# A change to a kernel

A Trainium2 kernel in raw Bass. Each change is traced through the code before it is run; then its result is given, and at the end why.

## The inputs

From the reference program:

~~~python
kernel_name = 'mk_conv_preact_d4_conv_nhwc768_r4_536b5c'
~~~

The reference program's inputs, by name, type and shape:

~~~text
x: float32 [1, 16, 16, 192]
L0_conv_qkv_w: float32 [192, 576]
L0_conv_qkv_b: float32 [576]
L0_conv_proj_w: float32 [192, 192]
L0_conv_proj_b: float32 [192]
L0_conv_rel_pos_h: float32 [31, 16]
L0_conv_rel_pos_w: float32 [31, 16]
L1_conv_wq: float32 [192, 192]
L1_conv_bq: float32 [192]
L1_conv_wk: float32 [192, 192]
L1_conv_bk: float32 [192]
L1_conv_wv: float32 [192, 192]
L1_conv_bv: float32 [192]
L1_conv_wo: float32 [192, 192]
L1_conv_bo: float32 [192]
L1_conv_attn_biases: float32 [12, 2]
L1_conv_ln1_g: float32 [192]
L1_conv_ln1_b: float32 [192]
L1_conv_ln3_g: float32 [192]
L1_conv_ln3_b: float32 [192]
L1_conv_w1: float32 [192, 768]
L1_conv_b1: float32 [768]
L1_conv_w2: float32 [768, 192]
L1_conv_b2: float32 [192]
L2_conv_registers: float32 [16, 192]
L2_conv_qkv_w: float32 [576, 192]
L2_conv_qkv_b: float32 [576]
L2_conv_out_w: float32 [192, 192]
L2_conv_out_b: float32 [192]
L3_conv_qkv_w: float32 [576, 192]
L3_conv_qkv_b: float32 [576]
L3_conv_proj_w: float32 [192, 192]
L3_conv_proj_b: float32 [192]
L3_conv_rel_pos_h: float32 [63, 16]
L3_conv_rel_pos_w: float32 [63, 16]
~~~

## The kernel

This version passes the check below. Parts that the changes do not touch are left out, as marked.

~~~python
from contextlib import ExitStack
import numpy as np
import concourse.bass as bass
from concourse import mybir
from concourse.alu_op_type import AluOpType as ALU
ACT = mybir.ActivationFunctionType
AX = mybir.AxisListType
F32 = mybir.dt.float32
F32R = mybir.dt.float32r
BF16 = mybir.dt.bfloat16
SIDE = 16
T = SIDE * SIDE
C = 192
CC = 96
NC = C // CC
HD = 16
NH = C // HD
HPC = CC // HD
P = 128
NG = 3
GH = 4
NPR = 6
DMA_WARM = (9, 30, 22, 20)
AHEAD = 6
NREG = 16
# ... lines 26 to 31 left out
GN_GROUP = C // 32
GN_EPS = 1e-5
LN_EPS = 1e-5
NREL = 2 * SIDE - 1
QK_SCALE = HD ** -0.5
# ... lines 37 to 52 stand in the diff
        XN = sb("XN", [CC, NC, T])
        FL = sb("FL", [CC, NC, T])
        DV = sb("DV", [CC, NC, T])
        SQ = sb("SQ", [CC, NC, T])
        EPS = sb("EPS", [P, 1])
        VE = sb("VE", [CC, T])
        Y0 = sb("Y0", [CC, T])
        YN = sb("YN", [CC, T])
        QF = sb("QF", [CC, NC, T])
        KF = sb("KF", [CC, NC, T])
        QH = sb("QH", [CC, NC, T], F32R)
# ... lines 64 to 75 stand in the diff
        VR = sb("VR", [P, NH, 32])
        PR = sb("PR", [P, NPR, 2 * T])
        PG = [sb(f"PG{i}", [P, T]) for i in range(2)]
        NM = [sb(f"NM{i}", [P, 2, P], F32R) for i in range(2)]
        MT = [sb(f"MT{i}", [P, T], F32R) for i in range(2)]
        U = [sb(f"U{i}", [P, T]) for i in range(2)]
        LD = [sb(f"LD{i}", [P, T]) for i in range(2)]
        RD = [sb(f"RD{i}", [P, T]) for i in range(2)]
        O = [sb(f"O{i}", [P, T]) for i in range(NG)]
        STAT = sb("STAT", [CC, NC, 6])
# ... lines 86 to 92 stand in the diff
        W1 = sb("W1", [CC, NC, FF])
# ... lines 94 to 101 stand in the diff
        HOT = sb("HOT", [P, T])
        MASK = sb("MASK", [P, T])
        BSEL = sb("BSEL", [P, P])
        PCOL = sb("PCOL", [P, 3])
        ABT = sb("ABT", [P, 2, NH])
        ABH = sb("ABH", [P, 2, NH], F32R)
        ABL = sb("ABL", [P, 2, NH])
        ABS = sb("ABS", [P, 3, NH])
        REGT = sb("REGT", [CC, NC, P])
        KRF = sb("KRF", [CC, NC, NREG])
        KRH = sb("KRH", [CC, NC, NREG], F32R)
        KRL = sb("KRL", [CC, NC, NREG], F32R)
# ... lines 114 to 116 left out
        IDR = sb("IDR", [P, P], F32R)
        SELM = sb("SELM", [P, GH, P], F32R)
        SELR = sb("SELR", [P, GH, 32])
        RINGS = [[ps(f"RING{r}{i}", [P, 512]) for i in range(2)] for r in range(2)]
        PA = ps("PA", [P, 512])
        PB = ps("PB", [P, 512])
# ... lines 123 to 132 stand in the diff
                found.append(("e", l, h))
            if l == 1:
                found += [("f", l, m) for m in range(FM // 2)]
# ... lines 136 to 155 stand in the diff
                 ("b1", B1, "b1"), ("wo2", WO[2], "wo2"), ("w3", WQKV[3], "w3"), ("wo3", WO[3], "wo3")]
        names = [f"{name} loaded" for name, _, _ in loads]
        names += ["ident", "backgrounds", "warm", "keys zero", "act chain", "dve chain", "pool chain", "hot rows",
                  "zero rows", "kr psum", "kr f", "kr parts", "kr stack", "vr psum", "vr", "ab cols",
# ... lines 160 to 174 stand in the diff
        signals |= {name: {1: 0} for name in ("kr f", "vr", "hid")}
        names += [name for name in signals if name not in names]
        sems = {name: ctx.enter_context(nc.semaphore(name.replace(" ", "_"))) for name in names}
        def sem(name):
            return sems[name]
        def upto(name, l, count):
            return sems[name], sum(c for k, c in signals[name].items() if k < l) + count
        def loaded(eng, *what):
            for name in what:
                eng.wait_ge(sem(f"{name} loaded"), 16)
        def vec(name, i):
            return VECS[:, VEC[name] + i:VEC[name] + i + 1]
        block = ctx.enter_context(nc.Block())
        @block.sync
        def _(sync):
            def load(wanted):
                for name, tile, src in wanted:
                    dst = tile[:, :, :] if len(tile.shape) == 3 else tile[:, :]
# ... lines 193 to 198 left out
        def _(pool):
# ... lines 200 to 207 left out
            for col in (slice(0, KEY0), slice(REG1, KW)):
                g.memset(KS[:, :, col].bitcast(F32), 0.0).then_inc(sem("keys zero"), 1)
            pool.wait_ge(sem("keys zero"), 2)
            loaded(pool, "vecs")
# ... lines 212 to 227 stand in the diff
                .then_inc(sem("hot rows"), 16)
            for stack in (KS[48:64, :, KEY0:REG1], QS[0][48:64, :, :], QS[1][48:64, :, :]):
                pool.dma_start(stack, a["zeros"]).then_inc(sem("zero rows"), 16)
            def move(l, signal, src, row, done):
                pool.wait_ge(*upto(signal, l, signals[signal][l]))
                stack = KS[row:row + HD, :, KEY0:REG1] if done == "k stack" else QS[l % 2][row:row + HD, :, :]
                pool.dma_start(stack, src[:, :, :]).then_inc(sem(done), 16)
            for l in range(LAYERS):
                if l == 2:
# ... lines 237 to 268 stand in the diff
        def _(act):
            n = [0]
            def link(ins):
                n[0] += 1
                ins.then_inc(sem("act chain"), 1)
                act.wait_ge(sem("act chain"), n[0])
            A = nc.scalar.activation
# ... lines 276 to 281 stand in the diff
                act.wait_ge(*upto("ve", l, 1))
                link(A(GT[:, 1, :], GT[:, 0, :], ACT.Ln))
                A(GT[:, 2, :], GT[:, 1, :], ACT.Exp, scale=-0.5).then_inc(sem("y0"), 1)
            def layer_norm(t):
                for i in range(NC):
                    act.wait_ge(*upto("dev", t, i + 1))
                    A(SQ[:, i, :], DV[:, i, :], ACT.Square).then_inc(sem("sq"), 1)
                act.wait_ge(*upto("ln var psum", t, 1))
                A(Y0[:, :], PB[0:CC, 0:T], ACT.Ln, bias=EPS[0:CC, :]).then_inc(sem("ln ln"), 1)
                act.wait_ge(*upto("ln ln", t, 1))
                A(Y0[:, :], Y0[:, :], ACT.Exp, scale=-0.5).then_inc(sem("ln y0"), 1)
                g, b = ("ln1g", "ln1b") if t == 1 else ("ln3g", "ln3b")
                for i in range(NC):
                    act.wait_ge(*upto("ln t", t, i + 1))
# ... lines 296 to 325 stand in the diff
                    act.wait_ge(*upto("scores", l, GH * (g - 1)))
                A(MT[g % 2][:, :], PA[:, 0:T], ACT.Copy).then_inc(sem("mt"), 1)
            def probs(l, h):
                act.wait_ge(*upto("scores", l, h + 1))
                if h >= NPR:
                    act.wait_ge(*upto("pv", l, h - NPR + 1))
                A(PR[:, h % NPR, :], slot("e", l, h)[:, :], ACT.Exp).then_inc(sem("probs"), 1)
            def reg_probs(l, g):
                act.wait_ge(*upto("reg psum", l, g + 1))
                if g >= 2:
                    act.wait_ge(*upto("pv", l, GH * (g - 1)))
                A(PG[g % 2][:, :], slot("r", l, g)[:, 0:T], ACT.Exp).then_inc(sem("reg probs"), 1)
            def recip(l, g):
# ... lines 339 to 341 left out
                link(A(LD[g % 2][:, :], PC[g % 2][:, T:2 * T], ACT.Ln))
                A(RD[g % 2][:, :], LD[g % 2][:, :], ACT.Exp, scale=-1.0).then_inc(sem("rd"), 1)
            act.preload_act_table_set("natural_log_exp_and_others")
            for l in range(LAYERS):
                rsqrt_gn(l)
# ... lines 347 to 353 stand in the diff
                    act.wait_ge(sem("kr psum"), 1)
                    for i in range(NC):
                        A(KRF[:, i, :], slot("kr", 0, 0)[0:CC, i * NREG:(i + 1) * NREG], ACT.Identity,
                          bias=vec("bk2", i)).then_inc(sem("kr f"), 1)
# ... lines 358 to 376 left out
                            .then_inc(sem("hid"), 1)
                    act.preload_act_table_set("natural_log_exp_and_others")
        @block.vector
        def _(dve):
            n = [0]
            def link(ins):
                n[0] += 1
                ins.then_inc(sem("dve chain"), 1)
                dve.wait_ge(sem("dve chain"), n[0])
            V = nc.vector
            def selectors():
                dve.wait_ge(sem("ident"), 1)
                V.tensor_copy(IDR[:, :], IDF[:, :]).then_inc(sem("idr"), 1)
                V.tensor_copy(SELM[:, :, :], IDF[:, 0:GH, None].to_broadcast([P, GH, P])).then_inc(sem("sels"), 1)
            def reg_selector():
                dve.wait_ge(sem("backgrounds"), 1)
# ... lines 393 to 405 stand in the diff
                link(V.scalar_tensor_tensor(out=ABS[r, 0:2], in0=ABL[r], scalar=PCOL[r, 1:2], in1=ABS[r, 0:2],
                                            op0=ALU.mult, op1=ALU.add))
                V.tensor_tensor(ABS[r, 2], ABS[r, 0], ABS[r, 1], ALU.subtract).then_inc(sem("ab cols"), 1)
            def group_norm(l, dst):
                for i in range(NC):
                    V.bn_stats(STAT[:, i, :], X[:, i, :]).then_inc(sem("channel stats"), 1)
                for i in range(NC):
                    dve.wait_ge(*upto("channel stats", l, i + 1))
                    V.bn_aggr(MS[:, i, :], STAT[:, i, :]).then_inc(sem("channel means"), 1)
                for i in range(NC):
                    dve.wait_ge(*upto("channel means", l, i + 1))
                    V.scalar_tensor_tensor(out=MS[:, i, 1:2], in0=MS[:, i, 0:1], scalar=MS[:, i, 0:1],
                                           in1=MS[:, i, 1:2], op0=ALU.mult, op1=ALU.add)\
                        .then_inc(sem("stats"), 1)
# ... lines 420 to 423 left out
                                       op0=ALU.add, op1=ALU.subtract).then_inc(sem("ve"), 1)
# ... lines 425 to 432 left out
                                    ALU.subtract, ALU.mult).then_inc(sem("xn"), 1)
# ... lines 434 to 449 left out
            def hi_lo(src, hi, lo, src_ready, hi_signal, hi_ready, lo_signal):
                dve.wait_ge(*src_ready)
                V.tensor_copy(hi, src).then_inc(sem(hi_signal), 1)
                dve.wait_ge(*hi_ready)
                V.tensor_tensor(lo, src, hi.bitcast(F32), ALU.subtract).then_inc(sem(lo_signal), 1)
            def rotate(l, dst, plain, swapped, b, bp, ready, done):
# ... lines 456 to 465 left out
                V.tensor_tensor(dst[:, :, :], RF[0][:, :, :], RF[1][:, :, :], ALU.add).then_inc(sem(done), 1)
            def queries_keys(l):
                if l == 1:
                    loaded(dve, "rope")
                    rotate(l, QF, PA, PC[0], "bq1", "bqp", "q psum", "qf")
                    hi_lo(QF[:, :, :], QH[:, :, :], QL[:, :, :], upto("qf", 1, 1), "qh", upto("qh", 1, 1), "ql")
# ... lines 472 to 484 stand in the diff
                                               scalar=vec(f"bk{l}", i), in1=KH[:, i, :].bitcast(F32), op0=ALU.add,
                                               op1=ALU.subtract).then_inc(sem("kl"), 1)
                dve.wait_ge(*upto("v psum", l, 1))
                if l == 0:
                    dve.wait_ge(sem("backgrounds"), 2)
                    loaded(dve, "vb")
                for c in range(2):
                    V.tensor_tensor(VX[:, c, :, 0:HD],
                                    slot("v", l, 0)[:, c * C:(c + 1) * C].rearrange("p (h d) -> p h d", h=NH),
# ... lines 494 to 505 stand in the diff
                    dve.wait_ge(*upto("mt psum", l, g - 1))
                dve.wait_ge(*upto("max psum", l, h + 1))
                n_keys = WINDOW if l == 2 else T
                V.tensor_reduce(NM[g % 2][:, :, h % GH],
                                slot("m", l, h)[:, 0:2 * n_keys].rearrange("p (q k) -> p q k", q=2),
                                AX.X, ALU.max, negate=True).then_inc(sem("max"), 1)
            def unnormalised(l, g):
                dve.wait_ge(*upto("pv", l, GH * (g + 1)))
                if g >= 2:
                    dve.wait_ge(*upto("o", l, g - 1))
                V.tensor_copy(U[g % 2][:, :], PC[g % 2][:, 0:T]).then_inc(sem("u"), 1)
            def normalised(l, g):
# ... lines 518 to 522 left out
                V.tensor_tensor(O[g][:, :], LD[g % 2][:, :], U[g % 2][:, :], ALU.mult).then_inc(sem("o"), 1)
            def registers():
                hi_lo(KRF[:, :, :], KRH[:, :, :], KRL[:, :, :], (sem("kr f"), NC), "kr parts", (sem("kr parts"), 1),
                      "kr parts")
# ... lines 527 to 533 stand in the diff
                    V.tensor_scalar(VR[q, j:NH:GH, 0:HD],
                                    VRB[q, :].rearrange("p (h d) -> p h d", h=NH)[:, j:NH:GH], PCOL[q, 2:3], None,
                                    ALU.mult).then_inc(sem("vr"), 1)
                    V.tensor_copy(VR[q, j:NH:GH, HD:32], PCOL[q, 2:3, None].to_broadcast([32, NG, HD]))\
                        .then_inc(sem("vr"), 1)
            selectors()
            loaded(dve, "x")
            for l in range(LAYERS):
# ... lines 542 to 558 left out
                if l != 1:
                    for i in range(NC):
                        ins = V.scalar_tensor_tensor(out=X[:, i, :], in0=PB[0:CC, i * T:(i + 1) * T],
# ... lines 562 to 581 left out
        def _(pe):
            M = nc.tensor.matmul
# ... lines 584 to 586 left out
            def take(*use):
                if number[use] >= 2:
                    former = uses[RING_OF[use[0]]][number[use] - 2]
                    for name, count in readers(*former):
                        pe.wait_ge(*upto(name, former[1], count))
                return slot(*use)
            def project(psum, w, c0, src, ready, n_ready):
                for m in range(NC):
                    for k in range(NC):
                        pe.wait_ge(ready, n_ready)
                        ins = M(psum[0:CC, m * T:(m + 1) * T], w[:, k, c0 + m * CC:c0 + (m + 1) * CC], src[:, k, :],
                                start=(k == 0), stop=(k == NC - 1))
                return ins
            def relative(l):
                pe.wait_ge(sem("rel b1"), 1)
                pe.wait_ge(sem("rel b2"), 1)
                pe.wait_ge(*upto("q b1", l, 1))
# ... lines 604 to 617 stand in the diff
                for q in range(2):
                    if l == 2:
                        keys = slice(0, WINDOW) if q == 0 else slice(REG1 + NREG - WINDOW, REG1 + NREG)
                    else:
                        keys = slice(KEY0, REG1)
                    n_keys = keys.stop - keys.start
                    ins = M(s[:, q * n_keys:(q + 1) * n_keys], QS[l % 2][:, h, q * P:(q + 1) * P], KS[:, h, keys],
                            start=True, stop=True)
                ins.then_inc(sem("max psum"), 1)
            def turn_maxima(l, g):
                pe.wait_ge(*upto("max", l, GH * (g + 1)))
# ... lines 629 to 633 left out
                for q in range(2):
                    ins = M(PA[:, q * P:(q + 1) * P], NM[g % 2][:, q, :], IDR[:, :], start=True, stop=True)
                ins.then_inc(sem("mt psum"), 1)
            def reg_scores(l, g):
# ... lines 638 to 640 left out
                for j in range(GH):
                    dst = s[32 * j:32 * j + 32, 0:T]
                    M(dst, KS[:, GH * g + j, REG1:KW].bitcast(F32), QS[l % 2][:, GH * g + j, :].bitcast(F32),
                      start=True, stop=False)
                    ins = M(dst, SELR[:, j, :], MT[g % 2][:, :].bitcast(F32), start=False, stop=True)
                ins.then_inc(sem("reg psum"), 1)
            def scores(l, h):
                s = take("e", l, h)
                pe.wait_ge(*upto("mt", l, h // GH + 1))
                for k in range(2):
                    dst = s[:, k * T:(k + 1) * T]
                    M(dst, KS[:, h, KEY0 + k * P:KEY0 + (k + 1) * P], QS[l % 2][:, h, :], start=True, stop=False)
                    ins = M(dst, SELM[:, h % GH, :], MT[h // GH % 2][:, :], start=False, stop=True)
                ins.then_inc(sem("scores"), 1)
            def values(l, h):
# ... lines 656 to 660 left out
                        pe.wait_ge(sem("vr"), 1 + 2 * GH)
# ... lines 662 to 665 left out
                dst = PC[g % 2][32 * j:32 * j + 32, 0:T]
                for k in range(2):
                    ins = M(dst, VX[:, k, h, :], PR[:, h % NPR, k * T:(k + 1) * T], start=(k == 0),
                            stop=(k == 1 and l != 2))
                if l == 2:
                    ins = M(dst, VR[:, h, :], PG[g % 2][:, :], start=False, stop=True)
# ... lines 672 to 678 left out
            def out_project(l, g):
# ... lines 680 to 682 left out
                for m in range(NC):
                    ins = M(PB[0:CC, m * T:(m + 1) * T], WO[l][:, g, m * CC:(m + 1) * CC], O[g][:, :],
# ... lines 685 to 687 left out
            def registers():
                s = take("kr", 0, 0)
                loaded(pe, "w2", "regt")
                pe.wait_ge(sem("k scaled"), 2 + SCALED.index("w2"))
                for m in range(NC):
                    for k in range(NC):
                        ins = M(s[0:CC, m * NREG:(m + 1) * NREG], WQKV[2][:, k, C + m * CC:C + (m + 1) * CC],
# ... lines 695 to 697 left out
                for k in range(NC):
                    ins = M(s[:, 0:C], REGT[:, k, :], WQKV[2][:, k, 2 * C:3 * C], start=(k == 0),
                            stop=(k == NC - 1))
                ins.then_inc(sem("vr psum"), 1)
            def layer_norm(t, free, ready, n_ready):
                pe.wait_ge(ready, n_ready)
                for k in range(NC):
                    ins = M(PA[0:CC, 0:T], ONESC[:, :], FL[:, k, :], start=(k == 0), stop=(k == NC - 1))
                ins.then_inc(sem("ln mean"), 1)
                keep_warm(free, 4)
                for k in range(NC):
                    pe.wait_ge(*upto("sq", t, k + 1))
                    ins = M(PB[0:CC, 0:T], ONESC[:, :], SQ[:, k, :], start=(k == 0), stop=(k == NC - 1))
# ... lines 711 to 716 left out
            for l in range(LAYERS):
                free = take("v", l, 0)[:, :]
                keep_warm(free, 9 if l == 0 else 12)
                if l == 0:
                    loaded(pe, "gavg")
                pe.wait_ge(*upto("stats", l, NC))
                M(PA[0:CC, 0:2 * NC], GAVG[:, :], MS[:, :, :], start=True, stop=True)\
                    .then_inc(sem("gstats"), 1)
# ... lines 725 to 741 stand in the diff
                s = take("v", l, 0)
# ... lines 743 to 749 stand in the diff
                if l == 0:
                    registers()
                    pe.wait_ge(sem("hot rows"), 16)
                    pe.wait_ge(sem("zero rows"), 48)
                    pe.wait_ge(sem("backgrounds"), 4)
                if l == 1:
                    pe.wait_ge(sem("ab rows"), NH)
                if l == 2:
# ... lines 758 to 767 stand in the diff
                turn_maxima(l, 0)
                for_maxima(l, AHEAD - 1)
                for h in range(NH):
                    g, j = h // GH, h % GH
# ... lines 772 to 791 left out
                if l == 1:
# ... lines 793 to 797 left out
                    for m in range(FM // 2):
                        s = take("f", 1, m)
                        for i in range(2):
                            for k in range(NC):
                                c = 2 * m + i
                                ins = M(s[:, i * T:(i + 1) * T], W1[:, k, c * P:(c + 1) * P], XN[:, k, :], start=(k == 0),
                                        stop=(k == NC - 1))
                        ins.then_inc(sem("hid psum"), 1)
                    for c in range(FM):
                        pe.wait_ge(sem("hid"), c + 1)
                        for m in range(NC):
                            ins = M(PA[0:CC, m * T:(m + 1) * T], W2[:, c, m * CC:(m + 1) * CC], hidden(c),
                                    start=(c == 0 and m == 0), stop=(c == FM - 1), skip_group_check=True)
                    ins.then_inc(sem("ff psum"), 1)
def layouts(inp):
# ... lines 813 to 820 stand in the diff
        return v.reshape(NC, CC).T
    def by_quadrant(w):
        padded = np.zeros((NG, GH, 32, C), f32)
        padded[:, :, :HD] = w.reshape(NG, GH, HD, C)
        return np.ascontiguousarray(padded.transpose(1, 2, 0, 3).reshape(P, NG, C))
# ... lines 826 to 846 stand in the diff
              "b2": L["L1_conv_b2"]}
    for name, v in named.items():
        vecs[:, VEC[name]:VEC[name] + NC] = column(v)
# ... lines 850 to 861 stand in the diff
    angle = (place.astype(f32)[:, None] / timescale).astype(f32)
    sin, cos = np.sin(angle).T, np.cos(angle).T
    rope = np.stack([np.repeat(np.concatenate([cos, cos]), HPC, 0), np.repeat(np.concatenate([-sin, sin]), HPC, 0)], 1)
# ... lines 865 to 883 stand in the diff
    for l in range(LAYERS):
        arrays[f"w{l}"] = chunks(wqkv[l])
        arrays[f"wo{l}"] = by_quadrant(wo[l])
    return {name: np.ascontiguousarray(v, dtype=f32) for name, v in arrays.items()}
# ... lines 888 to 898 left out
~~~

## The check

Each version is built for the chip and then run in the instruction-level simulator with its race detector on. The run must end, and the outputs must be finite and agree with the reference within bounds. A version can fail by a data race, a semaphore race, a deadlock, NaN or inf, wrong values, a read of memory that it has not written, or a refusal by the build. The simulator fills memory that was never written with NaN and refuses most reads of bytes that still belong to an earlier tile.

## Change 1, to the kernel above

~~~diff
--- before.py
+++ after.py
@@ -37,16 +37,18 @@
 MASKED = -2.0 ** 100
 LAYERS = 4
 REL_LAYERS = (0, 3)
-TERMS = ((0, 0), (0, 1), (1, 0), (0, 2), (1, 1), (2, 0))
+TERMS = ((0, 0), (0, 1), (1, 2))
+Q2 = NG * P
 VEC = {name: 2 * n for n, name in enumerate(
     [f"bk{l}" for l in range(LAYERS)] + ["bkp"]
     + [f"{v}{l}" for l in range(LAYERS) for v in ("bq", "bo")] + ["bqp", "ln1g", "ln1b", "ln3g", "ln3b", "b2"])}
 SCALED = ("w0", "w2", "w1", "wp", "w3")
-REL_ROWS = {"row h": 64, "row l": 80, "col h": 96, "col l": 112}
 def build(nc, a, out):
     with ExitStack() as ctx:
         def sb(name, shape, dt=F32):
             return ctx.enter_context(nc.sbuf_tensor(name, shape, dt))
+        def key_column(l):
+            return Q2 if l in REL_LAYERS else C
         def ps(name, shape):
             return ctx.enter_context(nc.psum_tensor(name, shape, F32))
         X = sb("X", [CC, NC, T])
@@ -64,12 +66,15 @@
         QL = sb("QL", [CC, NC, T], F32R)
         KH = sb("KH", [CC, NC, T], F32R)
         KL = sb("KL", [CC, NC, T], F32R)
-        QB = sb("QB", [CC, 3, NC, T], BF16)
-        QC = sb("QC", [CC, 3 * NC, SIDE, SIDE], BF16)
-        QR = sb("QR", [CC, NC, T])
+        QD = sb("QD", [P, NG, T])
+        QHL = sb("QHL", [P, NG, T], F32R)
+        QB = sb("QB", [P, 2, NG, T], BF16)
+        QC = sb("QC", [P, 2 * NG, SIDE, SIDE], BF16)
+        QR = sb("QR", [P, NG, T])
+        Q1 = sb("Q1", [64, NG, T], BF16)
         RF = [sb(f"RF{i}", [CC, NC, T]) for i in range(2)]
-        RH = [sb(f"RH{i}", [CC, NC, T], F32R) for i in range(2)]
-        RL = [sb(f"RL{i}", [CC, NC, T], F32R) for i in range(2)]
+        RH = sb("RH", [P, NG, T], F32R)
+        RL = sb("RL", [P, NG, T], F32R)
         QS = [sb(f"QS{i}", [P, NH, T], F32R) for i in range(2)]
         KS = sb("KS", [P, NH, KW], F32R)
         VX = sb("VX", [P, 2, NH, 32])
@@ -86,7 +91,7 @@
         MS = sb("MS", [CC, NC, 2])
         GM = sb("GM", [CC, NC, 2])
         GT = sb("GT", [CC, 6, NC])
-        WQKV = [sb(f"WQKV{l}", [CC, NC, 3 * C]) for l in range(LAYERS)]
+        WQKV = [sb(f"WQKV{l}", [CC, NC, key_column(l) + 2 * C]) for l in range(LAYERS)]
         WP = sb("WP", [CC, NC, 2 * C])
         WO = [sb(f"WO{l}", [P, NG, C]) for l in range(LAYERS)]
         VB = sb("VB", [P, LAYERS, C])
@@ -94,8 +99,9 @@
         W2 = sb("W2", [P, FM, C])
         B1 = sb("B1", [P, FM])
         VECS = sb("VECS", [CC, 2 * len(VEC)])
-        RELT = sb("RELT", [CC, 4, HPC * 32])
-        RELB = sb("RELB", [CC, 3, 4, HPC * 32], BF16)
+        QBIAS = sb("QBIAS", [P, len(REL_LAYERS), NG])
+        RELT = sb("RELT", [P, 4, GH * 32])
+        RELB = sb("RELB", [P, 3, 4, GH * 32], BF16)
         ROPE = sb("ROPE", [CC, 2, T])
         GAVG = sb("GAVG", [CC, CC])
         ONESC = sb("ONESC", [CC, CC])
@@ -123,10 +129,11 @@
         PC = [ps(f"PC{i}", [P, 512]) for i in range(2)]
         def hidden(m):
             return PR[:, m // 2, m % 2 * T:(m % 2 + 1) * T]
-        RING_OF = {"v": 0, "kr": 0, "vr": 0, "m": 0, "r": 1, "e": 1, "f": 1}
+        RING_OF = {"v": 0, "kr": 0, "vr": 0, "m": 0, "q": 1, "r": 1, "e": 1, "f": 1}
         def ring_order(l):
             found = [("v", l, 0)] + ([("kr", 0, 0), ("vr", 0, 0)] if l == 0 else [])
             found += [("m", l, h) for h in range(NH)]
+            found += [("q", l, 0)] if l in REL_LAYERS else []
             for h in range(NH):
                 if l == 2 and h % GH == 0:
                     found.append(("r", l, h // GH))
@@ -136,20 +143,26 @@
             return found
         def readers(kind, l, i):
             return {"v": [("v", 2)], "m": [("max", i + 1)], "e": [("probs", i + 1)], "r": [("reg probs", i + 1)],
-                    "f": [("hid", 2 * i + 2)], "kr": [("kr f", NC)], "vr": [("vr", 1)]}[kind]
+                    "f": [("hid", 2 * i + 2)], "kr": [("kr f", NC)], "q": [("qf", NG)], "vr": [("vr", 1)]}[kind]
         uses = [[], []]
         for l in range(LAYERS):
             for use in ring_order(l):
                 uses[RING_OF[use[0]]].append(use)
         number = {use: n for ring in uses for n, use in enumerate(ring)}
-        def rel_psum(w, i):
+        def rel_psum(w, b):
             if w == 0:
-                return PC[0][0:CC, :].rearrange("p (r k c) -> p k r c", r=SIDE, k=NC)[:, i]
-            return PC[1][0:CC, :].rearrange("p (c k r) -> p k r c", c=SIDE, k=NC)[:, i]
+                return PC[b][0:64, 0:NG * P].rearrange("p (r g c) -> p g r c", r=SIDE // 2, g=NG)
+            return PC[b][64:128, 0:NG * P].rearrange("p (c g r) -> p g r c", c=SIDE // 2, g=NG)
+        def q_psum(l, g):
+            return PA[:, g * T:(g + 1) * T] if g < 2 else slot("q", l, 0)[:, 0:T]
+        def rel_part(tile, w, b):
+            if w == 0:
+                return tile[0:64, :, :].rearrange("p g (b r c) -> p b g r c", b=2, r=SIDE // 2)[:, b]
+            return tile[64:128, :, :].rearrange("p g (r b c) -> p b g r c", r=SIDE, b=2)[:, b]
         def slot(*use):
             return RINGS[RING_OF[use[0]]][number[use] % 2]
         loads = [("x", X, "xT"), ("gavg", GAVG, "gavg"), ("vecs", VECS, "vecs"), ("w0", WQKV[0], "w0"),
-                 ("relt", RELT, "relt"), ("vb", VB, "vb"), ("w2", WQKV[2], "w2"), ("regt", REGT, "regt")]
+                 ("qbias", QBIAS, "qbias"), ("relt", RELT, "relt"), ("vb", VB, "vb"), ("w2", WQKV[2], "w2"), ("regt", REGT, "regt")]
         loads += [("pcol", PCOL, "pcol"), ("bsel", BSEL, "bsel"), ("wo0", WO[0], "wo0"),
                  ("hot", HOT, "hot"), ("abt", ABT, "abt"), ("w1", WQKV[1], "w1"), ("wp", WP, "wp"),
                  ("rope", ROPE, "rope"), ("wo1", WO[1], "wo1"), ("ff1", W1, "ff1"), ("ff2", W2, "ff2"),
@@ -160,15 +173,17 @@
                   "ab rows", "mask rows", "k scaled", "rel b0", "rel r", "rel b1", "rel b2", "idr", "sels",
                   "stored", "hid psum", "hid", "ff psum"]
         signals = {name: {l: count for l in range(LAYERS)} for name, count in {
-            "channel stats": NC, "channel means": NC, "stats": 2, "gstats": 1, "ve": 1, "y0": 1, "xn": 2, "q psum": 1, "k psum": 1, "v psum": 1, "qh": 1,
-            "ql": 1, "q stack": 3 * 16, "k stack": 3 * 16, "max psum": NH, "max": NH, "v": 2, "mt psum": NG, "mt": NG,
+            "channel stats": NC, "channel means": NC, "stats": 2, "gstats": 1, "ve": 1, "y0": 1, "xn": 2, "k psum": 1, "v psum": 1, "qh": 1,
+            "ql": 1, "k stack": 3 * 16, "max psum": NH, "max": NH, "v": 2, "mt psum": NG, "mt": NG,
             "scores": NH, "probs": NH, "pv": NH, "u": NG, "d psum": NG, "rd": NG, "o": NG, "y psum": 1}.items()}
-        signals |= {name: {l: 1 if l == 1 else NC for l in range(LAYERS)} for name in ("qf", "kh", "kl")}
+        signals |= {name: {l: 1 if l == 1 else NC for l in range(LAYERS)} for name in ("kh", "kl")}
+        signals |= {"q psum": {0: NG, 1: 1, 2: 1, 3: NG}, "qf": {0: NG, 1: 1, 2: NC, 3: NG},
+                    "q stack": {0: 2 * 16, 1: 3 * 16, 2: 3 * 16, 3: 2 * 16}}
         signals |= {"kf": {1: 1}}
         signals |= {"x": {l: 3 * NC if l == 1 else NC for l in range(LAYERS)}}
         signals |= {name: {l: count for l in REL_LAYERS} for name, count in {
-            "q b0": 1, "q r": 1, "q b1": 1, "q b2": 1, "q cols": 1, "rel psum": 2, "row h": NC, "col h": NC, "row l": NC,
-            "col l": NC, "rel stack": 4 * 16}.items()}
+            "q b0": 2, "q r": 1, "q b1": 1, "q1": 1, "q b2": 1, "q cols": 2, "rel psum": 2, "rel h": 4, "rel l": 4,
+            "rel stack": 2 * 16}.items()}
         signals |= {name: {t: count for t in (1, 3)} for name, count in {
             "ln mean": 1, "dev": 2, "sq": 2, "ln var psum": 1, "ln ve": 1, "ln ln": 1, "ln y0": 1, "ln t": 2, "ni": 2}.items()}
         signals |= {name: {2: NG} for name in ("reg psum", "reg probs")}
@@ -212,16 +227,15 @@
             key_biases = VECS[:, 0:2 * (LAYERS + 1)]
             g.tensor_scalar(key_biases, key_biases, QK_SCALE, None, ALU.mult).then_inc(sem("k scaled"), 1)
             pool.wait_ge(sem("k scaled"), 1)
-            def scale_keys(name, w):
+            def scale_keys(name, w, first=C):
                 loaded(pool, name)
-                g.tensor_scalar(w[:, :, C:2 * C], w[:, :, C:2 * C], QK_SCALE, None, ALU.mult)\
+                g.tensor_scalar(w[:, :, first:first + C], w[:, :, first:first + C], QK_SCALE, None, ALU.mult)\
                     .then_inc(sem("k scaled"), 1)
                 pool.wait_ge(sem("k scaled"), 2 + SCALED.index(name))
-            scale_keys("w0", WQKV[0])
+            scale_keys("w0", WQKV[0], Q2)
             for n, (tile, value) in enumerate((
                     (SELR[:, :, :], 0.0), (VX[:, :, :, :], 1.0), (NM[0][:, :, :].bitcast(F32), 0.0),
-                    (NM[1][:, :, :].bitcast(F32), 0.0), (ONESC[:, :], 1.0 / C), (EPS[:, :], LN_EPS), (VR[:, :, :], 0.0),
-                    (QS[1][96:128, :, :].bitcast(F32), 0.0))):
+                    (NM[1][:, :, :].bitcast(F32), 0.0), (ONESC[:, :], 1.0 / C), (EPS[:, :], LN_EPS), (VR[:, :, :], 0.0))):
                 g.memset(tile, value).then_inc(sem("backgrounds"), 1)
                 pool.wait_ge(sem("backgrounds"), n + 1)
             pool.dma_start(KS[64:128, :, KEY0:REG1], a["hot"][64:128, None, :].to_broadcast([64, NH, T]))\
@@ -237,32 +251,39 @@
                     pool.wait_ge(*upto("scores", 0, NH))
                     pool.dma_start(QS[0][64:128, :, :], a["mask"][64:128, None, :].to_broadcast([64, NH, T]))\
                         .then_inc(sem("mask rows"), 16)
-                move(l, "qh", QH, 0, "q stack")
-                move(l, "qh", QH, 16, "q stack")
-                move(l, "ql", QL, 32, "q stack")
+                if l in REL_LAYERS:
+                    pool.wait_ge(*upto("qh", l, 1))
+                    pool.dma_start(QS[l % 2][32:48, :, :], QHL[0:64, :, :]).then_inc(sem("q stack"), 16)
+                    pool.wait_ge(*upto("ql", l, 1))
+                    pool.dma_start(QS[l % 2][0:32, :, :], QHL[:, :, :]).then_inc(sem("q stack"), 16)
+                else:
+                    move(l, "qh", QH, 0, "q stack")
+                    move(l, "qh", QH, 32, "q stack")
+                    move(l, "ql", QL, 16, "q stack")
                 move(l, "kh", KH, 0, "k stack")
-                move(l, "kl", KL, 16, "k stack")
-                move(l, "kh", KH, 32, "k stack")
+                move(l, "kh", KH, 16, "k stack")
+                move(l, "kl", KL, 32, "k stack")
                 if l == 0:
                     scale_keys("w2", WQKV[2])
                 if l in REL_LAYERS:
-                    for w, parts in enumerate((("row h", "row l"), ("col h", "col l"))):
-                        for part, src in zip(parts, (RH[w], RL[w])):
-                            move(l, part, src, REL_ROWS[part], "rel stack")
+                    pool.wait_ge(*upto("rel h", l, 4))
+                    pool.dma_start(QS[l % 2][64:96, :, :], RH[:, :, :]).then_inc(sem("rel stack"), 16)
+                    pool.wait_ge(*upto("rel l", l, 4))
+                    pool.dma_start(QS[l % 2][96:128, :, :], RL[:, :, :]).then_inc(sem("rel stack"), 16)
                 if l == 0:
                     pool.wait_ge(sem("ab cols"), 1)
                     loaded(pool, "hot")
                     for h in range(NH):
-                        g.tensor_scalar(QS[1][64:96, h, :], HOT[64:96, :], ABS[64:96, 2, h:h + 1],
-                                        ABS[64:96, 1, h:h + 1], ALU.mult, ALU.add).then_inc(sem("ab rows"), 1)
+                        g.tensor_scalar(QS[1][64:128, h, :], HOT[64:128, :], ABS[64:128, 2, h:h + 1],
+                                        ABS[64:128, 1, h:h + 1], ALU.mult, ALU.add).then_inc(sem("ab rows"), 1)
                         pool.wait_ge(sem("ab rows"), h + 1)
                     scale_keys("w1", WQKV[1])
                     scale_keys("wp", WP)
-                    scale_keys("w3", WQKV[3])
+                    scale_keys("w3", WQKV[3], Q2)
                 if l == 1:
                     pool.wait_ge(sem("kr parts"), 2)
                     for col in (0, REG1):
-                        for row, src in ((0, KRH), (32, KRH), (16, KRL)):
+                        for row, src in ((0, KRH), (16, KRH), (32, KRL)):
                             pool.dma_start(KS[row:row + HD, :, col:col + NREG], src[:, :, :])\
                                 .then_inc(sem("kr stack"), 16)
         @block.scalar
@@ -276,6 +297,7 @@
             def rel_parts():
                 loaded(act, "relt")
                 A(RELB[:, 0], RELT[:, :, :], ACT.Copy).then_inc(sem("rel b0"), 1)
+                A(RELB[0:64, 2], RELT[0:64, :, :], ACT.Copy).then_inc(sem("rel b0"), 1)
                 act.wait_ge(sem("rel r"), 1)
                 A(RELB[:, 1], RELT[:, :, :], ACT.Copy).then_inc(sem("rel b1"), 1)
             def rsqrt_gn(l):
@@ -296,30 +318,41 @@
                     A(XN[:, i, :], SQ[:, i, :], ACT.Identity, bias=vec(b, i), scale=vec(g, i))\
                         .then_inc(sem("ni"), 1)
             def queries_keys(l):
-                if l != 1:
+                if l == 2:
                     act.wait_ge(*upto("q psum", l, 1))
                     for i in range(NC):
-                        A(QF[:, i, :], PA[0:CC, i * T:(i + 1) * T], ACT.Identity, bias=vec(f"bq{l}", i))\
+                        A(QF[:, i, :], PA[0:CC, i * T:(i + 1) * T], ACT.Identity, bias=vec("bq2", i))\
                             .then_inc(sem("qf"), 1)
                 if l in REL_LAYERS:
-                    act.wait_ge(*upto("qf", l, NC))
-                    A(QB[:, 0], QF[:, :, :], ACT.Copy).then_inc(sem("q b0"), 1)
+                    if l == 0:
+                        loaded(act, "qbias")
+                    for g in range(NG):
+                        act.wait_ge(*upto("q psum", l, max(g + 1, 2)))
+                        A(QD[:, g, :], q_psum(l, g), ACT.Identity, bias=QBIAS[:, REL_LAYERS.index(l), g:g + 1])\
+                            .then_inc(sem("qf"), 1)
+                    act.wait_ge(*upto("qf", l, NG))
+                    A(QB[:, 0], QD[:, :, :], ACT.Copy).then_inc(sem("q b0"), 1)
+                    A(QB[64:128, 1], QD[64:128, :, :], ACT.Copy).then_inc(sem("q b0"), 1)
                     act.wait_ge(*upto("q r", l, 1))
-                    A(QB[:, 1], QR[:, :, :], ACT.Copy).then_inc(sem("q b1"), 1)
+                    A(QB[64:128, 0], QR[64:128, :, :], ACT.Copy).then_inc(sem("q b1"), 1)
                 if l != 1:
                     act.wait_ge(*upto("k psum", l, 1))
                     for i in range(NC):
                         A(KH[:, i, :], PB[0:CC, i * T:(i + 1) * T], ACT.Identity, bias=vec(f"bk{l}", i))\
                             .then_inc(sem("kh"), 1)
                 if l in REL_LAYERS:
+                    act.wait_ge(*upto("q b1", l, 1))
+                    A(cols(0), rows(0), ACT.Copy).then_inc(sem("q cols"), 1)
                     act.wait_ge(*upto("q b2", l, 1))
-                    A(QC[:, :, :, :], QB[:, :, :, :].rearrange("p t k (r c) -> p (t k) c r", r=SIDE), ACT.Copy)\
-                        .then_inc(sem("q cols"), 1)
-                    for w, signal in enumerate(("row h", "col h")):
+                    A(cols(1), rows(1), ACT.Copy).then_inc(sem("q cols"), 1)
+                    for w in range(2):
                         act.wait_ge(*upto("rel psum", l, w + 1))
-                        for i in range(NC):
-                            A(RH[w][:, i, :].rearrange("p (r c) -> p r c", r=SIDE), rel_psum(w, i), ACT.Copy)\
-                                .then_inc(sem(signal), 1)
+                        for b in range(2):
+                            A(rel_part(RH, w, b), rel_psum(w, b), ACT.Copy).then_inc(sem("rel h"), 1)
+            def cols(pair):
+                return QC[:, pair * NG:(pair + 1) * NG, :, :]
+            def rows(pair):
+                return QB[:, pair].rearrange("p g (r c) -> p g c r", r=SIDE)
             def maxima(l, g):
                 act.wait_ge(*upto("mt psum", l, g + 1))
                 if g >= 2:
@@ -347,7 +380,7 @@
                 if l == 0:
                     rel_parts()
                 if l == 1:
-                    act.wait_ge(sem("backgrounds"), 8)
+                    act.wait_ge(sem("backgrounds"), 7)
                     layer_norm(1)
                 queries_keys(l)
                 if l == 0:
@@ -393,13 +426,14 @@
                 V.tensor_copy(SELR[:, :, 0:NREG], IDF[:, 0:GH, None].to_broadcast([P, GH, NREG]))\
                     .then_inc(sem("sels"), 1)
             def rel_parts():
-                dve.wait_ge(sem("rel b0"), 1)
+                dve.wait_ge(sem("rel b0"), 2)
                 V.tensor_tensor(RELT[:, :, :], RELT[:, :, :], RELB[:, 0], ALU.subtract).then_inc(sem("rel r"), 1)
                 dve.wait_ge(sem("rel b1"), 1)
-                V.tensor_tensor(RELB[:, 2], RELT[:, :, :], RELB[:, 1], ALU.subtract).then_inc(sem("rel b2"), 1)
+                V.tensor_tensor(RELB[64:128, 2], RELT[64:128, :, :], RELB[64:128, 1], ALU.subtract)\
+                    .then_inc(sem("rel b2"), 1)
             def bias_cols():
                 loaded(dve, "abt", "pcol")
-                r = slice(64, 96)
+                r = slice(64, 128)
                 link(V.tensor_copy(ABH[r], ABT[r]))
                 link(V.tensor_tensor(ABL[r], ABT[r], ABH[r].bitcast(F32), ALU.subtract))
                 link(V.tensor_scalar(ABS[r, 0:2], ABH[r].bitcast(F32), PCOL[r, 0:1], None, ALU.mult))
@@ -472,13 +506,20 @@
                     rotate(l, KF, PB, PC[1], "bk1", "bkp", "k psum", "kf")
                     hi_lo(KF[:, :, :], KH[:, :, :], KL[:, :, :], upto("kf", 1, 1), "kh", upto("kh", 1, 1), "kl")
                 else:
-                    if l in REL_LAYERS:
-                        dve.wait_ge(*upto("q b0", l, 1))
-                        V.tensor_tensor(QR[:, :, :], QF[:, :, :], QB[:, 0], ALU.subtract).then_inc(sem("q r"), 1)
-                    hi_lo(QF[:, :, :], QH[:, :, :], QL[:, :, :], upto("qf", l, NC), "qh", upto("qh", l, 1), "ql")
-                    if l in REL_LAYERS:
-                        dve.wait_ge(*upto("q b1", l, 1))
-                        V.tensor_tensor(QB[:, 2], QR[:, :, :], QB[:, 1], ALU.subtract).then_inc(sem("q b2"), 1)
+                    if l == 2:
+                        hi_lo(QF[:, :, :], QH[:, :, :], QL[:, :, :], upto("qf", l, NC), "qh", upto("qh", l, 1), "ql")
+                    else:
+                        dve.wait_ge(*upto("qf", l, NG))
+                        V.tensor_copy(QHL[:, :, :], QD[:, :, :]).then_inc(sem("qh"), 1)
+                        dve.wait_ge(*upto("q b0", l, 2))
+                        V.tensor_tensor(QR[:, :, :], QD[:, :, :], QB[:, 0], ALU.subtract).then_inc(sem("q r"), 1)
+                        dve.wait_ge(*upto("q r", l, 1))
+                        V.tensor_copy(Q1[:, :, :], QR[0:64, :, :]).then_inc(sem("q1"), 1)
+                        dve.wait_ge(*upto("q1", l, 1))
+                        V.tensor_tensor(QB[0:64, 1], QR[0:64, :, :], Q1[:, :, :], ALU.subtract)\
+                            .then_inc(sem("q b2"), 1)
+                        V.tensor_tensor(QHL[64:128, :, :], QD[64:128, :, :], QHL[64:128, :, :].bitcast(F32),
+                                        ALU.subtract).then_inc(sem("ql"), 1)
                     dve.wait_ge(*upto("kh", l, NC))
                     for i in range(NC):
                         V.scalar_tensor_tensor(out=KL[:, i, :], in0=PB[0:CC, i * T:(i + 1) * T],
@@ -494,12 +535,11 @@
                                     VB[:, l, :].rearrange("p (h d) -> p h d", h=NH), ALU.add)\
                         .then_inc(sem("v"), 1)
                 if l in REL_LAYERS:
-                    for w, parts in enumerate((("row h", "row l"), ("col h", "col l"))):
-                        dve.wait_ge(*upto(parts[0], l, NC))
-                        for i in range(NC):
-                            V.tensor_tensor(RL[w][:, i, :].rearrange("p (r c) -> p r c", r=SIDE), rel_psum(w, i),
-                                            RH[w][:, i, :].bitcast(F32).rearrange("p (r c) -> p r c", r=SIDE),
-                                            ALU.subtract).then_inc(sem(parts[1]), 1)
+                    for w in range(2):
+                        for b in range(2):
+                            dve.wait_ge(*upto("rel h", l, 2 * w + b + 1))
+                            V.tensor_tensor(rel_part(RL, w, b), rel_psum(w, b), rel_part(RH, w, b).bitcast(F32),
+                                            ALU.subtract).then_inc(sem("rel l"), 1)
             def maximum(l, h):
                 g = h // GH
                 if g >= 2 and h % GH == 0:
@@ -527,7 +567,7 @@
                 dve.wait_ge(sem("vr psum"), 1)
                 V.tensor_tensor(VRB[:, :], slot("vr", 0, 0)[:, 0:C], VB[:, 2, :], ALU.add).then_inc(sem("vr"), 1)
                 dve.wait_ge(sem("vr"), 1)
-                dve.wait_ge(sem("backgrounds"), 8)
+                dve.wait_ge(sem("backgrounds"), 7)
                 loaded(dve, "pcol")
                 for j in range(GH):
                     q = slice(32 * j, 32 * j + 32)
@@ -604,14 +644,15 @@
                 pe.wait_ge(*upto("q b2", l, 1))
                 for w in range(2):
                     if w == 1:
-                        pe.wait_ge(*upto("q cols", l, 1))
+                        pe.wait_ge(*upto("q cols", l, 2))
                     table = 2 * REL_LAYERS.index(l) + w
                     for i in range(SIDE):
-                        for t, (tp, qp) in enumerate(TERMS):
-                            lhsT = RELB[:, tp, table, (SIDE - 1 - i) * HPC:(NREL - i) * HPC]
-                            q = QB[:, qp, :, i * SIDE:(i + 1) * SIDE] if w == 0 else QC[:, qp * NC:(qp + 1) * NC, i, :]
-                            ins = M(PC[w][0:CC, i * 2 * SIDE:(i + 1) * 2 * SIDE].rearrange("p (k c) -> p k c", k=NC),
-                                    lhsT, q, start=(t == 0), stop=(t == len(TERMS) - 1))
+                        out = PC[i // 8][64 * w:64 * w + 64, i % 8 * NG * SIDE:(i % 8 + 1) * NG * SIDE]
+                        for t, (qp, tp) in enumerate(TERMS):
+                            lhsT = RELB[:, tp, table, (SIDE - 1 - i) * GH:(NREL - i) * GH]
+                            q = QB[:, qp, :, i * SIDE:(i + 1) * SIDE] if w == 0 else QC[:, qp * NG:(qp + 1) * NG, i, :]
+                            ins = M(out.rearrange("p (g c) -> p g c", g=NG), lhsT, q, start=(t == 0),
+                                    stop=(t == len(TERMS) - 1))
                     ins.then_inc(sem("rel psum"), 1)
             def for_maxima(l, h):
                 s = take("m", l, h)
@@ -725,17 +766,26 @@
                 keep_warm(free, 8)
                 ready = upto("xn", l, NC)
                 if l == 1:
-                    pe.wait_ge(sem("backgrounds"), 8)
+                    pe.wait_ge(sem("backgrounds"), 7)
                     layer_norm(1, free, *ready)
                     ready = upto("ni", 1, NC)
                 loaded(pe, f"w{l}")
-                last = project(PA, WQKV[l], 0, XN, *ready)
-                if l == 1:
-                    loaded(pe, "wp")
-                    last = project(PC[0], WP, 0, XN, *ready)
-                last.then_inc(sem("q psum"), 1)
+                if l in REL_LAYERS:
+                    for g in range(NG):
+                        dst = q_psum(l, g) if g < 2 else take("q", l, 0)[:, 0:T]
+                        for k in range(NC):
+                            pe.wait_ge(*ready)
+                            ins = M(dst, WQKV[l][:, k, g * P:(g + 1) * P], XN[:, k, :], start=(k == 0),
+                                    stop=(k == NC - 1))
+                        ins.then_inc(sem("q psum"), 1)
+                else:
+                    last = project(PA, WQKV[l], 0, XN, *ready)
+                    if l == 1:
+                        loaded(pe, "wp")
+                        last = project(PC[0], WP, 0, XN, *ready)
+                    last.then_inc(sem("q psum"), 1)
                 pe.wait_ge(sem("k scaled"), 2 + SCALED.index("wp" if l == 1 else f"w{l}"))
-                last = project(PB, WQKV[l], C, XN, *ready)
+                last = project(PB, WQKV[l], key_column(l), XN, *ready)
                 if l == 1:
                     last = project(PC[1], WP, C, XN, *ready)
                 last.then_inc(sem("k psum"), 1)
@@ -743,7 +793,7 @@
                 for c in range(2):
                     for k in range(NC):
                         ins = M(s[:, c * C:(c + 1) * C], XN[:, k, c * P:(c + 1) * P],
-                                WQKV[l][:, k, 2 * C:3 * C], start=(k == 0), stop=(k == NC - 1))
+                                WQKV[l][:, k, key_column(l) + C:key_column(l) + 2 * C], start=(k == 0), stop=(k == NC - 1))
                 ins.then_inc(sem("v psum"), 1)
                 if l in REL_LAYERS:
                     relative(l)
@@ -758,10 +808,10 @@
                     pe.wait_ge(sem("mask rows"), 16)
                     pe.wait_ge(sem("kr stack"), 6 * 16)
                 keep_warm(take("m", l, 0)[:, :], DMA_WARM[l])
-                pe.wait_ge(*upto("q stack", l, 48))
+                pe.wait_ge(*upto("q stack", l, signals["q stack"][l]))
                 pe.wait_ge(*upto("k stack", l, 48))
                 if l in REL_LAYERS:
-                    pe.wait_ge(*upto("rel stack", l, 64))
+                    pe.wait_ge(*upto("rel stack", l, 32))
                 for h in range(AHEAD - 1):
                     for_maxima(l, h)
                     keep_warm(PB[:, :], 2 if h else 0)
@@ -813,8 +863,10 @@
     f32 = np.float32
     heads = np.arange(NH)
     order = np.arange(C).reshape(HPC, NC, HD).transpose(1, 2, 0).reshape(C)
-    def qk_order(w):
-        return np.concatenate([w[..., order], w[..., C + order], w[..., 2 * C:]], -1)
+    order2 = np.arange(C).reshape(GH, NG, HD).transpose(1, 2, 0).reshape(NG, 64)
+    def qk_order(l, w):
+        q = w[..., np.tile(order2, (1, 2)).reshape(Q2)] if l in REL_LAYERS else w[..., order]
+        return np.concatenate([q, w[..., C + order], w[..., 2 * C:]], -1)
     def chunks(w):
         return np.ascontiguousarray(w.reshape(NC, CC, -1).transpose(1, 0, 2))
     def column(v):
@@ -826,21 +878,22 @@
     def swapped(w):
         return w.reshape(*w.shape[:-1], NH, 2, HD // 2)[..., ::-1, :].reshape(w.shape)
     def toeplitz(rel):
-        t = np.zeros((HD, HPC, 32, HPC), f32)
-        for r in range(HPC):
-            t[:, r, :NREL, r] = rel[:NREL][::-1].T
-        return t.reshape(CC, HPC * 32)
+        t = np.zeros((2, HD, GH, 32, GH), f32)
+        for j in range(GH):
+            t[:, :, j, :NREL, j] = rel[:NREL][::-1].T
+        return t.reshape(P, GH * 32)
     L = {k: np.asarray(v) for k, v in inp.items()}
     wqkv = [L["L0_conv_qkv_w"], np.concatenate([L["L1_conv_wq"], L["L1_conv_wk"], L["L1_conv_wv"]], 1),
             L["L2_conv_qkv_w"].T, L["L3_conv_qkv_w"].T]
     bqkv = [L["L0_conv_qkv_b"], np.concatenate([L["L1_conv_bq"], L["L1_conv_bk"], L["L1_conv_bv"]]),
             L["L2_conv_qkv_b"], L["L3_conv_qkv_b"]]
-    wqkv = [qk_order(w) for w in wqkv]
-    bqkv = [qk_order(b) for b in bqkv]
+    wqkv = [qk_order(l, w) for l, w in enumerate(wqkv)]
+    bqkv = [qk_order(l, b) for l, b in enumerate(bqkv)]
     wo = [L["L0_conv_proj_w"], L["L1_conv_wo"], L["L2_conv_out_w"].T, L["L3_conv_proj_w"].T]
     bo = [L["L0_conv_proj_b"], L["L1_conv_bo"], L["L2_conv_out_b"], L["L3_conv_proj_b"]]
     vecs = np.zeros((CC, 2 * len(VEC)), f32)
-    named = {f"b{v}{l}": (bqkv[l][n * C:(n + 1) * C]) for l in range(LAYERS) for n, v in enumerate("qk")}
+    named = {f"bk{l}": bqkv[l][-2 * C:-C] for l in range(LAYERS)}
+    named |= {f"bq{l}": bqkv[l][:C] for l in (1, 2)}
     named |= {f"bo{l}": bo[l] for l in range(LAYERS)}
     named |= {"bqp": swapped(L["L1_conv_bq"])[order], "bkp": swapped(L["L1_conv_bk"])[order], "ln1g": L["L1_conv_ln1_g"],
               "ln1b": L["L1_conv_ln1_b"], "ln3g": L["L1_conv_ln3_g"], "ln3b": L["L1_conv_ln3_b"],
@@ -850,12 +903,12 @@
     place = np.arange(T)
     row, col, k = place // SIDE, place % SIDE, np.arange(SIDE)[:, None]
     hot = np.zeros((P, T), f32)
-    hot[64:80] = hot[80:96] = row == k
-    hot[96:112] = hot[112:128] = col == k
+    hot[64:80] = hot[96:112] = row == k
+    hot[80:96] = hot[112:128] = col == k
     first = np.clip(np.arange(SIDE) - 3, 0, SIDE - 7)
     mask = np.zeros((P, T), f32)
     mask[64:80] = np.where((k >= first[row]) & (k < first[row] + 7), 0, MASKED)
-    mask[96:112] = np.where((k >= first[col]) & (k < first[col] + 7), 0, MASKED)
+    mask[80:96] = np.where((k >= first[col]) & (k < first[col] + 7), 0, MASKED)
     angles = HD // 4
     timescale = np.concatenate([f32(10000.0) ** (f32(2) * np.arange(angles, dtype=f32) / f32(HD)),
                                 np.full(HD // 2 - angles, np.inf, f32)]).astype(f32)
@@ -865,19 +918,20 @@
     group = np.arange(CC) // GN_GROUP
     pcol = np.zeros((P, 3), f32)
     pcol[64:80, 0] = 1
-    pcol[80:96, 1] = 1
+    pcol[96:112, 1] = 1
     pcol[:, 2] = np.arange(P) % 32 < NREG
     bsel = np.zeros((P, P), f32)
     for j in range(GH):
         bsel[32 * j + HD, 32 * j:32 * j + 32] = 1
     abt = np.zeros((P, 2, NH), f32)
-    abt[64:96] = L["L1_conv_attn_biases"].T
+    abt[64:128] = L["L1_conv_attn_biases"].T
     regt = np.zeros((CC, NC, GH, 32), f32)
     regt[:, :, :, :NREG] = chunks(L["L2_conv_registers"].T)[:, :, None, :]
     arrays = {"xT": chunks(L["x"].reshape(T, C).T), "vecs": vecs, "gavg": (group[:, None] == group) / f32(GN_GROUP),
               "pcol": pcol, "relt": np.stack([toeplitz(L[f"L{l}_conv_rel_pos_{v}"]) for l in REL_LAYERS for v in "hw"], 1),
               "hot": hot, "zeros": np.zeros((HD, NH, T), f32), "mask": mask, "abt": abt, "bsel": bsel, "rope": rope, "regt": regt.reshape(CC, NC, P),
-              "vb": np.broadcast_to(np.stack([b[2 * C:] for b in bqkv]), (P, LAYERS, C)),
+              "qbias": np.stack([bqkv[l][:Q2].reshape(NG, P).T for l in REL_LAYERS], 1),
+              "vb": np.broadcast_to(np.stack([b[-C:] for b in bqkv]), (P, LAYERS, C)),
               "wp": chunks(np.concatenate([swapped(L["L1_conv_wq"])[:, order], swapped(L["L1_conv_wk"])[:, order]], 1)),
               "ff1": chunks(L["L1_conv_w1"]), "ff2": L["L1_conv_w2"].reshape(FM, P, C).transpose(1, 0, 2),
               "b1": L["L1_conv_b1"].reshape(FM, P).T}
~~~

### Trace

1. The diff, in order.
 - Constants: `TERMS` becomes three (q slot, table slot) pairs, `Q2` = 384, `REL_ROWS` goes, `key_column(l)` is new.
 - Tiles: QD, QHL, Q1, QBIAS are new. QB, QC, QR, RH, RL, RELT, RELB get 128 partitions. WQKV[0] and WQKV[3] widen to 768 columns.
 - PSUM: ring 1 gains a "q" use; `rel_psum` halves PC[0] and PC[1] by partition.
 - Signals: new counts for "q psum", "qf", "q stack", "q b0", "q cols", "rel h", "rel l", "rel stack", and the new "q1".
 - Pool: `scale_keys` offset, eighth memset removed, q and rel stacking, ab rows 64:128, row order 0/16/32.
 - Act, DVE, PE: `rel_parts`, `queries_keys`, `relative`, projection.
 - Host: column order, Toeplitz table, hot, mask, pcol, abt, qbias.

2. Query layout. `order2` gives column d*4+j of group g as channel (3j+g)*16+d; `np.tile` doubles it, so partitions 0:64 and 64:128 both hold q. The move `QS[l % 2][0:32, :, :], QHL[:, :, :]` pairs equal counts: 128*3*256 = 32*12*256. Source (p, g) lands at row p//4, head 3(p%4)+g. For p=5, g=2 that is row 1, head 5, and channel 5*16+1 matches. The reshaping DMA form is already used by `move` (96x2 to 16x12).

3. Products. q rows are 0:16 high, 16:32 low (QHL[64:128]), 32:48 high. Keys are high, high, low, so the products are hh, lh, hl. The other layers use qh at 0 and 32 and ql at 16, and the registers use KRH at 0 and 16, KRL at 32. These agree.

4. Six bf16 terms. QB slot 0 ends as top q0, bottom q1 (`QB[64:128, 0]` from QR); slot 1 is top q2, bottom q0. RELB slots are t0, t1, and top t0 with bottom t2. The pairs (0,0), (0,1), (1,2) give q0t0+q1t0, q0t1+q1t1, q2t0+q0t2: the old six. For i=0 the table columns are 60:124, for i=15 they are 0:64; both are 64 wide, within 128. The value is rel[15+i-k] at output partition 4k+j.

5. Are the bf16 pieces ordered? Act writes `QB[:, 0]` and `QB[64:128, 1]`, two increments; DVE waits for 2 before QR. Act waits "q r" before overwriting QB[64:128,0], so DVE has finished reading it. DVE waits "q r", then "q1", then writes QB[0:64,1] and raises "q b2". PE waits "q b1" and "q b2"; `cols(0)` follows "q b1" and `cols(1)` follows "q b2". For tables, DVE waits "rel b0" 2, which covers both Act reads of RELT before the in-place subtraction; "rel b1" precedes the last piece. Every byte has a writer first.

6. Does DVE read QHL too early? `V.tensor_copy(QHL...)` raises "qh", and the subtraction into QHL[64:128] waits only for later signals, "q r" and "q1". Both come from later DVE instructions. The Trainium skill's PSUM page calls the VectorE queue strict FIFO, and its VectorE page says one intervening DVE op removes the same-engine stale read; here two stand between and their completion is awaited. The first DMA reads QHL[0:64] and the subtraction writes 64:128, so they are disjoint; the second DMA waits for "ql". Ordered.

7. PSUM for q. Groups 0 and 1 fill PA at columns 0:256 and 256:512, one after the other, so each `start` finds no open group. Act waits `max(g + 1, 2)`, so PE has left PA before Act reads it. Group 2 takes ring 1. At l=0 its number is 0, with no wait; e0 takes number 1; e1 takes number 2 and waits for "qf" 3. At l=3 it waits for the probs of an earlier l=2 head, all of which precede the layer's end. No cycle appears: Act needs "q r", DVE needs "q b0", and PE's k and v projections need neither.

8. Relative PSUM. `out` is PC[i//8], partitions 64w:64w+64, columns (i%8)*48; i=15 ends at 384, within a bank. Can two engines meet? After "rel psum" 1, Act reads PC[b][0:64] while PE may write PC[b][64:128] for w=1. The bank is shared but the quadrants are 0-1 against 2-3. The Trainium skill's PSUM page says different quadrants of one bank run clean, and that a `first_mm` clears only the quadrants written. For DVE against Act, DVE waits "rel h" 2w+b+1: it reads PC[0][0:64] while Act reads PC[1][0:64], and later Act is at 64:128. No pair shares bank and quadrant.

9. Shapes of those reads. w=0: `rel_part` is [64,3,8,16] and psum (r g c) is [64,3,8,16]. w=1: both are [64,3,16,8]. Each has three free dimensions after the partition; input starts match (64 with 64), and only one input is PSUM. RH then goes to QS 64:96 with row parts at 64:80 and column parts at 80:96; RL goes to 96:128. Hot now has rows at 64:80 and 96:112, columns at 80:96 and 112:128, and the mask uses 64:80 and 80:96. Consistent.

10. The removed memset of QS[1][96:128]. Who writes those rows before l=1? `g.tensor_scalar(QS[1][64:128, h, :], ...)` for all 12 heads, from HOT, ABS and pcol on 64:128, with `bias_cols` widened to match and abt filled there. Rows 80:96 and 112:128 have both pcol entries 0, giving zeros. PE waits "ab rows" NH. The three printed waits for 8 become 7, the new number of memsets; VR is still covered.

11. Counts. "q stack" is 32, 48, 48, 32 and PE waits `signals["q stack"][l]`; "rel stack" is 2*16 and PE waits 32; "rel h" is 4 per layer. All waits on shared DMA semaphores are for full totals.

12. Host and loads. k starts at 384 or 192, v at `key_column(l) + C`; biases use [-2C:-C] and [-C:]. qbias [128,2,3] fits QBIAS, and Act waits for it. Net growth is about 7 KiB per partition; the total cannot be formed from the printed lines. The body of `load` is left out.

13. Nothing traced ends in failure. The riskiest new access is Act reading PC[b][0:64] while PE writes PC[b][64:128]; `64 * w:64 * w + 64` keeps them in different quadrants. Next comes the QHL subtraction, held by the "q1" wait. The forecast is that the version passes, with some risk left in how strictly banks are checked.

Verdict before the run: it passes the check (chance of passing: 77 in 100).

### Result

The version passed the check.

## Why change 1 passed

A near version failed with a data race:

~~~text
PsumBankConflict: PSUM bank conflict (core 0): Activation READ(PA) and the earlier PE WRITE(PA) both use PSUM bank 4, partitions 0-31, and nothing orders them: the earlier instruction is PE instruction #22 and engine Activation is only synchronized with PE instructions through #20.
Prior Instruction I-1053 :  PE Matmult wait:S[xn]>=2 out=[dt.float32@PA_set+256:[[512, 128], [1, 256]]] in=[dt.float32@XN_set+256:[[512, 96], [1, 256]], dt.float32@WQKV0_set+896:[[1536, 96], [1, 128]]] start_tensor_calc=False stop_tensor_calc=True tile_size=(128, 128) tile_position=(0, 0)  update:S[q_psum]++1
[cut]
~~~

From that version to this one:

~~~diff
--- before.py
+++ after.py
@@ -328,5 +328,5 @@
                         loaded(act, "qbias")
                     for g in range(NG):
-                        act.wait_ge(*upto("q psum", l, g + 1))
+                        act.wait_ge(*upto("q psum", l, max(g + 1, 2)))
                         A(QD[:, g, :], q_psum(l, g), ACT.Identity, bias=QBIAS[:, REL_LAYERS.index(l), g:g + 1])\
                             .then_inc(sem("qf"), 1)
~~~

The easiest place to break is PA, which holds two query groups: `PA[:, g * T:(g + 1) * T] if g < 2`. Both halves lie in one bank and on the same 128 partitions. PE raises "q psum" after each group, so a count of 1 means only that columns 0:256 are done, while PE may still write columns 256:512.

The line that closes it is `act.wait_ge(*upto("q psum", l, max(g + 1, 2)))`. At l=0 the waits are 2, 2, 3 for g = 0, 1, 2. Act therefore first reads PA after PE's last query write there, and group 2 lies in a ring slot.

The near version waits `g + 1`, so 1 at g=0. Its message fits: the prior Matmult writes `PA_set+256` from `WQKV0_set+896`, which is 768 + 128, hence k=1 of group 1, and Activation is synchronized only through #20 while that write is #22. The Activation READ is likely the g=0 one; the printed part gives it no columns.

The deciding rule, in the message and the PSUM page alike, is bank by 32-partition quadrant, not address. The page measured collisions at disjoint columns on the chip too; this kernel was not run there.

The trace in hindsight. The forecast was right. Step 7 decided it: "Act waits `max(g + 1, 2)`, so PE has left PA before Act reads it", which is exactly the order that the near version lacks.

Step 6 is false in one count, "here two stand between": three DVE instructions stand between the QHL copy and the QHL subtraction (into QR, Q1 and `QB[0:64, 1]`), and two of them are awaited, through "q r" and "q1". Its ordering conclusion holds.

Step 12's growth recounts to 7192 bytes, about 7 KiB; it formed no space total, because lines that the total needs are left out. Its "The body of `load` is left out" is too wide: the first two lines of that body are printed, and only the rest is left out. The pass settles that the build found room.

Step 13 left open how strictly banks are checked. The runs answer for the checker: disjoint columns in one quadrant are refused when unordered, and the PC split by quadrants was accepted.

To carry over. When a change puts two separately signalled matmul outputs into one PSUM bank and the same quadrants, check that the first reader on another engine waits for the last write to that bank, not just for the columns it reads, or that the later write waits for that read.
